# A change to a kernel

A Trainium2 kernel in raw Bass. Each change is traced through the code before it is run; then its result is given, and at the end why.

## The inputs

The reference program's inputs, by name, type and shape:

~~~text
L0_attn_h: float32 [32, 256, 128]
L0_attn_Wl: float32 [128, 128]
L0_attn_Wr: float32 [128, 128]
L0_attn_att_l: float32 [1, 16]
L0_attn_att_r: float32 [1, 16]
L0_attn_Wf: float32 [128, 128]
L0_attn_ln_gamma: float32 [128]
L0_attn_ln_beta: float32 [128]
L0_ffn_w_gate: float32 [352, 128]
L0_ffn_w_up: float32 [352, 128]
L0_ffn_w_down: float32 [128, 352]
L1_attn_Wqkv_w: float32 [384, 128]
L1_attn_Wqkv_b: float32 [384]
L1_attn_out_w: float32 [128, 128]
L1_attn_out_b: float32 [128]
L1_attn_distance_decay: float32 [1]
L1_ffn_wg: float32 [8, 128]
L1_ffn_bg: float32 [8]
L1_ffn_Wgate: float32 [8, 512, 128]
L1_ffn_Wup: float32 [8, 512, 128]
L1_ffn_Wdown: float32 [8, 128, 512]
~~~

## The kernel

This version passes the check below. Parts that the changes do not touch are left out, as marked.

~~~python
import concourse.bass as bass
from concourse import mybir
from contextlib import ExitStack
F32 = mybir.dt.float32
BF16 = mybir.dt.bfloat16
I32 = mybir.dt.int32
U32 = mybir.dt.uint32
ALU = mybir.AluOpType
ACT = mybir.ActivationFunctionType
X = mybir.AxisListType.X
P = 128
LN_EPS = 1e-5
BANK = 512
class Count:
    def __init__(self, sem):
        self.sem, self.base, self.n, self.per, self.rounds, self.it = sem, 0, 0, 0, 0, None
# ... lines 17 to 20 left out
        self.base, self.n, self.it, self.per, self.rounds = self.base + self.n, 0, it, per, rounds
    def leave(self):
        assert self.n == self.per, (self.sem, self.n, self.per)
        self.base, self.n, self.it = self.base + self.per * self.rounds, 0, None
# ... lines 25 to 27 left out
def build(nc, h, w_lr_t, att, wf_t, ln_gamma, ln_beta, w_gate_up, w_down, w_qkv_t, qk_bias, v_bias,
          w_out_t, out_bias, distance_decay, wg_t, bg, w_gate_t, w_up_t, w_down_t, out, stage=99, dbg=None):
    TOK, D = h.shape
    NT = TOK // P
    NB = NT // 2
    S = 2 * P
    H0, HD0 = 8, 16
    H1, HD1 = 16, 8
    FI = w_down.shape[1]
    BLK = 16
    NE = wg_t.shape[1]
    HID = w_gate_t.shape[2]
    HC = HID // P
    ctx = ExitStack()
    with ctx:
        def sb(name, shape, dt=F32):
            return ctx.enter_context(nc.sbuf_tensor(name, shape, dt))
        def sem(name):
            return ctx.enter_context(nc.semaphore(name))
        bank = [ctx.enter_context(nc.psum_tensor(f"bank{i}", [P, BANK], F32)) for i in range(8)]
        x = sb("x", [P, NT * D])
        y = sb("y", [P, (NT + 4) * D])
        ident = sb("ident", [P, P])
# ... lines 51 to 58 stand in the diff
        wdm = sb("wdm", [P, NE * HID])
        wqkv = sb("wqkv", [P, 3 * D])
# ... lines 61 to 63 left out
        ob = sb("ob", [P, D])
        wgt = sb("wgt", [P, NE])
        bgb = sb("bgb", [P, NE])
        dd = sb("dd", [P, 1])
        decay = sb("decay", [P, 2 * S])
# ... lines 69 to 74 stand in the diff
        def sbp(name, shape, dt=F32):
            return until_l1.enter_context(nc.sbuf_tensor(name, shape, dt))
        ones = sbp("ones", [P, P])
        stats = sbp("stats", [P, NT * 6])
        mean = sbp("mean", [P, NT])
# ... lines 80 to 87 stand in the diff
            done.mark(dve.tensor_tensor(ln_a[:, :], st6[:, :, 1], st6[:, :, 4], ALU.add))
            done.mark(dve.tensor_tensor(ln_b[:, :], st6[:, :, 1], st6[:, :, 4], ALU.subtract))
# ... lines 90 to 94 left out
            dve.scalar_tensor_tensor(ln_a[:, :], rstd[:, :], 1.0 / D, ln_b[:, :], ALU.mult,
                                     ALU.add).then_inc(var_ready, 1)
# ... lines 97 to 115 left out
        DC = -(-FI // P)
        DR = FI - (DC - 1) * P
# ... lines 118 to 141 left out
        def fp4_steps(dve, done, src, amax, scale, inv, t1, t2, dst, nblk, last=None):
# ... lines 143 to 306 left out
        CH = min(P, NB * H0)
# ... lines 308 to 520 left out
        with nc.Block() as block:
            @block.vector
            def _(dve):
# ... lines 524 to 543 left out
                def stage_b(r):
                    for j in range(FU):
                        dve.wait_ge(silu_ready, r * FU + j + 1)
                        for k in range(2):
                            ins = dve.tensor_tensor(hq[j][:, k * FI:(k + 1) * FI], sg[j][:, k * FI:(k + 1) * FI],
# ... lines 549 to 554 left out
                def stage_c(r):
                    for j in range(FU):
# ... lines 557 to 559 left out
                        for k in range(2):
                            ins = dve.tensor_tensor(v[:, k, :], v[:, k, :], bank[4 * j + 2 * k][:, DC * P:DC * P + D], ALU.add)
# ... lines 562 to 564 left out
                    for j in range(FU):
                        n = r * FU + j
                        for k in range(2):
                            ins = dve.bn_stats(stats[:, bass.ds((n * 2 + k) * 6, 6)], x[:, bass.ds((n * 2 + k) * D, D)])
# ... lines 569 to 588 left out
            def _(pool):
# ... lines 590 to 599 left out
                def hidden(r):
                    for j in range(FU):
                        fp4_finish(pool, r * FU + j, hq[j][:, :], HB, q1[j], q2[j], qs[j], fh_added, fh_sub, fh_quant)
# ... lines 603 to 608 left out
            def _(act):
                def tokens(r, first=False):
                    if not first:
                        act.wait_ge(ly_added, r * FU)
                    for j in range(FU):
                        for k in range(2):
                            t = (r * FU + j) * 2 + k
                            ins = act.activation(ly[j][:, k * D:(k + 1) * D], y[:, bass.ds(t * D, D)], ACT.Identity,
                                                 bias=mr2[:, bass.ds(t, 1)], scale=rstd2[:, bass.ds(t, 1)])
                        ins.then_inc(ly_ready, 1)
                    for j in range(FU):
                        act.wait_ge(xqT_ready, r * FU + j + 1)
                        for k in range(2):
                            ins = act.activation(xqT[j][:, k * P:(k + 1) * P], bank[4 * j + 2 * k][:, 0:P], ACT.Copy)
                        ins.then_inc(xqT_copied, 1)
                    for j in range(FU):
                        act.wait_ge(gu_ready, r * FU + j + 1)
                        for k in range(2):
                            ins = act.activation(sg[j][:, k * FI:(k + 1) * FI], bank[4 * j + 2 * k][:, 0:FI], ACT.Silu)
                        ins.then_inc(silu_ready, 1)
                def hidden(r):
                    for j in range(FU):
                        act.wait_ge(hqT_ready, r * FU + j + 1)
                        for k in range(2):
                            b = bank[4 * j + 2 * k]
                            o = k * DC * P
                            act.activation(hqT[j][:, o:o + (DC - 1) * P], b[:, 0:(DC - 1) * P], ACT.Copy)
                            ins = act.activation(hqT[j][0:DR, o + (DC - 1) * P:o + DC * P], b[0:DR, (DC - 1) * P:DC * P], ACT.Copy)
                        ins.then_inc(hqT_copied, 1)
# ... lines 638 to 645 left out
            def _(pe):
# ... lines 647 to 665 left out
                def hidden(r, last=False):
                    if not last:
                        pe.wait_ge(silu_ready, (r + 2) * FU)
                    for j in range(FU):
                        pe.wait_ge(fh_quant, r * FU + j + 1)
                        for k in range(2):
                            for c in range(DC):
                                m = P if c < DC - 1 else DR
                                mm = pe.transpose(bank[4 * j + 2 * k][0:m, c * P:(c + 1) * P],
                                                  hq[j][:, k * FI + c * P:k * FI + c * P + m], ident[:, :])
                        mm.then_inc(hqT_ready, 1)
                    for j in range(FU):
                        pe.wait_ge(hqT_copied, r * FU + j + 1)
                        for k in range(2):
                            for c in range(DC):
                                m = P if c < DC - 1 else DR
                                o = (k * DC + c) * P
                                mm = pe.matmul(bank[4 * j + 2 * k][:, DC * P:DC * P + D], hqT[j][0:m, o:o + P],
                                               wdn[0:m, c * D:(c + 1) * D], start=(c == 0), stop=(c == DC - 1))
                        mm.then_inc(ffn_ready, 1)
# ... lines 686 to 692 left out
        if stage == 2:
# ... lines 694 to 699 left out
            l0.close()
# ... lines 701 to 707 stand in the diff
        def sbr(name, shape, dt=F32):
            return rt.enter_context(nc.sbuf_tensor(name, shape, dt))
# ... lines 710 to 716 stand in the diff
        rev = sbr("rev", [P, NE])
        ebase_i = sbr("ebase_i", [P, NE], I32)
# ... lines 719 to 724 left out
        cnt = sbr("cnt", [P, NE])
        cnt_i = sbr("cnt_i", [P, NE], I32)
# ... lines 727 to 733 stand in the diff
        slotf = sbr("slotf", [P, NT])
        dist_i = sbr("dist_i", [P, 2 * S], I32)
        dist = sbr("dist", [P, 2 * S])
# ... lines 737 to 743 stand in the diff
            @block.sync
            def _(sp):
                for dst, src in ((wqkv[:, :], w_qkv_t), (wo[:, :], w_out_t), (qkb[:, :], qk_bias),
# ... lines 747 to 749 left out
                    sp.dma_start(dst, src).then_inc(w1_loaded[0], 16)
                for dst, src in ((wgm, w_gate_t), (wum, w_up_t), (wdm, w_down_t)):
# ... lines 752 to 758 stand in the diff
            def _(pool):
                pool.iota(revi[:, :], [[-1, NE]], base=NE, channel_multiplier=0).then_inc(iotas, 1)
                pool.iota(part_i[:, :], [[0, 1]], base=0, channel_multiplier=1).then_inc(iotas, 1)
# ... lines 762 to 783 stand in the diff
                    for j in range(RU):
# ... lines 785 to 787 left out
                act.activation(decay[:, :], dist[:, :], ACT.Exp, scale=-1.0).then_inc(dec_exp, 1)
# ... lines 789 to 791 left out
            def _(pe):
                pe.wait_ge(w1_loaded[0], 128)
# ... lines 794 to 813 left out
            def _(dve):
# ... lines 815 to 820 left out
                dve.sem_inc(lg_done, 1)
                with dve.Fori(0, RDS) as it:
                    for j in range(RU):
                        n = it * RU + j
                        norm_tiles(dve, n * 2, xnR_in[j])
                        norm_tiles(dve, n * 2, y[:, bass.ds(n * S, S)]).then_inc(rx_ready, 1)
                    for j in range(RU):
                        n = it * RU + j
                        dve.wait_ge(lg_ready, n + 1)
                        dve.tensor_tensor(by_e(lg[:, bass.ds(n * 2 * NE, 2 * NE)]), by_e(bank[4 + j][:, 0:2 * NE]),
                                          over_t(bgb[:, :], 2), ALU.add).then_inc(lg_done, 1)
                c = rt_c
                def then(*ins):
# ... lines 834 to 840 stand in the diff
                dve.wait_ge(w1_loaded[0], 128)
# ... lines 842 to 846 left out
                dve.wait_ge(lg_done, NB + 1)
# ... lines 848 to 885 left out
                then(dve.tensor_tensor(padrow[:, :], cnt[:, :], ebase[:, :], ALU.add),
                     dve.tensor_scalar(tl[:, :], cnt[:, :], float(P - 1), None, ALU.add))
                then(dve.tensor_scalar(padrow[:, :], padrow[:, :], part[:, 0:1], None, ALU.add),
# ... lines 889 to 895 stand in the diff
                    then(dve.tensor_copy(dst[:, 0:s], src[:, 0:s]),
                         dve.tensor_tensor(dst[:, s:NE], src[:, s:NE], src[:, 0:NE - s], ALU.add))
# ... lines 898 to 919 left out
        if stage == 25:
            dsem = sem("dsem")
            dbg2 = sb("dbg2", [P, D])
            with nc.Block() as block:
                @block.vector
                def _(dve):
                    dve.memset(dbg2[:, :], 0.0).then_inc(dsem, 1)
                    dve.wait_ge(dsem, 1)
                    dve.tensor_copy(dbg2[:, 0:min(D, 2 * TT)], table[:, 0:min(D, 2 * TT)]).then_inc(dsem, 1)
# ... lines 929 to 933 left out
            return
# ... lines 935 to 945 stand in the diff
                return n * NM + BEFORE.index(op)
            return MISC_OPS.index(op) + (3 if isinstance(n, int) and n == 0 and op in MISC_OPS[:3] else n * NM)
# ... lines 948 to 951 left out
        ma = ExitStack()
# ... lines 953 to 958 stand in the diff
        qst = [sbm(f"qst{j}", [KZ, H1 * S], BF16) for j in range(2)]
        kst = [sbm(f"kst{j}", [KZ, H1 * S], BF16) for j in range(2)]
        va = [sbm(f"va{j}", [P, 2 * H1 * VW]) for j in range(2)]
        sc = [sbm(f"sc{j}", [P, BANK]) for j in range(4)]
        pt = [sbm(f"pt{j}", [P, BANK]) for j in range(2 * HG)]
        rmx = sbm("rmx", [P, 4 * QT])
# ... lines 965 to 975 stand in the diff
        misc_full, misc_free = sem("m_misc_full"), sem("m_misc_free")
        gu_full, tanh_done, h_done = sem("m_gu"), sem("m_tanh"), sem("m_h")
        hT_full, hT_copied, yx_full, yx_copied = sem("m_hT"), sem("m_hT_copied"), sem("m_yx"), sem("m_yx_copied")
        dve_passed, pool_passed, sp_passed = sem("m_dve_passed"), sem("m_pool_passed"), sem("m_sp_passed")
        h_half, qk_ready = sem("m_h_half"), sem("m_qk_ready")
# ... lines 981 to 1002 stand in the diff
                def load_rows(i, t):
                    row = sp.value_load(table[0:1, bass.ds(t, 1)], min_val=0, max_val=DUMMY)
                    sp.dma_start(xr[i][:, :], x_rows[bass.ds(row, P), :]).then_inc(x_in[i], 16)
                def store_rows(i, t):
                    sp.dma_start(y_rows[bass.ds(t * P, P), :], yx[i][:, 0:D]).then_inc(y_out[i], 16)
                def stack(k, j):
                    sp.wait_ge(parts_done, k + 1)
                    sp.sem_inc(sp_passed, 1)
                    sp.dma_start(parts_dram[j].rearrange("p a s n -> p (a s n)"), qkp[:, :]).then_inc(parts_out, 16)
                    sp.wait_ge(parts_out, (k + 1) * 16)
                    sp.sem_inc(sp_passed, 1)
                    for r, (a, b) in enumerate(PAIRS):
                        for s, dst, part in ((0, qst[j], a), (1, kst[j], b)):
# ... lines 1016 to 1046 stand in the diff
                def op_prepare(op, j):
                    if op == "nT":
# ... lines 1049 to 1054 left out
                    else:
                        for k in range(2):
# ... lines 1057 to 1067 stand in the diff
                        for c in range(HC):
                            mm = pe.transpose(G_BANK[:, c * P:(c + 1) * P], hh[:, c * P:(c + 1) * P], ident[:, :])
                        mm.then_inc(hT_full, 1)
                    else:
                        pe.wait_ge(hT_copied, t + 1)
# ... lines 1073 to 1082 stand in the diff
                    pe.wait_ge(subbed, n * UNITS + s - LAG + 1 + EARLY)
                    pe.wait_ge(exped, n * UNITS + s - LAG - 1 + EARLY)
# ... lines 1085 to 1089 left out
                def values(m, g, j):
                    pe.wait_ge(exped, m * UNITS + (g + 1) * HG + EARLY)
# ... lines 1092 to 1099 left out
                def out_op(n, op):
                    pe.wait_ge(misc_free, use(n, op))
                    if op[:2] == "oT":
                        i = int(op[2:])
                        pe.wait_ge(ot_done, (n - (op in BEFORE)) * NHG + i + 2)
                    for k in range(QT):
                        if op[:2] == "oT":
                            mm = pe.transpose(misc[:, k * P:(k + 1) * P], ot[i % 2][:, k * P:(k + 1) * P], ident[:, :])
                        elif op == "aT":
                            mm = pe.transpose(misc[:, k * P:(k + 1) * P], at[:, k * D:(k + 1) * D], ident[:, :])
                        else:
# ... lines 1111 to 1117 stand in the diff
                    for s in range(UNITS):
                        pe.wait_ge(scored_max, n * UNITS + s - 1 + EARLY)
                        for i in range(QT):
                            mm = pe.matmul(S_BANK[s % 2][:, i * S:(i + 1) * S], qst[j][:, s * S + i * P:s * S + (i + 1) * P],
                                           kst[j][:, s * S:(s + 1) * S], start=True, stop=True)
# ... lines 1123 to 1128 stand in the diff
                        for op in SLOT_OPS.get(s, []):
                            if op in ("nT", "qk", "v"):
                                pe.wait_ge(misc_free, use(n, op))
# ... lines 1132 to 1145 stand in the diff
                for m, op in enumerate(("nT", "qk", "v")):
                    if m:
                        pe.wait_ge(misc_free, m)
# ... lines 1149 to 1157 stand in the diff
                    g = groups(NB, s, PV)
                    if g and s < PV:
                        values(g[0], g[1], (NB - 1) % 2)
# ... lines 1161 to 1170 stand in the diff
                    dst = {"nT": nT, "aT": atT}[op]
                    act.wait_ge(misc_full, m + 1)
                    act.activation(dst[:, :], misc[:, 0:S], ACT.Copy).then_inc(misc_free, 1)
                def split_a(k):
# ... lines 1175 to 1177 left out
                    act.activation(qkp[:, 0:2 * S], qk[:, :], ACT.Copy).then_inc(part1, 1)
                def split_b(k):
                    act.wait_ge(rest1, k + 1)
                    act.activation(qkp[:, 2 * S:4 * S], qk[:, :], ACT.Copy).then_inc(part2, 1)
                def tanh(t):
                    act.wait_ge(gu_full, t + 1)
                    act.activation(hh[:, :], G_BANK[:, :], ACT.Tanh, scale=0.5).then_inc(tanh_done, 1)
                def hidden_T(t):
                    act.wait_ge(hT_full, t + 1)
                    act.activation(hT[:, :], G_BANK[:, :], ACT.Copy).then_inc(hT_copied, 1)
                def exp(n, s):
                    u = (s - LAG) % UNITS
# ... lines 1190 to 1195 stand in the diff
                        if not (isinstance(m, int) and m == 0):
                            act.wait_ge(misc_full, use(m, "oT3") + 1 if g else m * NM)
# ... lines 1198 to 1231 stand in the diff
                    g = groups(NB, s, PV + 1)
                    if g and s < PV + 1:
# ... lines 1234 to 1242 stand in the diff
                    dve.wait_ge(misc_full, m + 1)
                    if not (isinstance(k, int) and k == 0):
                        dve.wait_ge(parts_done, k)
                    dve.tensor_tensor(qk[:, :].rearrange("p (s n) -> p s n", s=2), misc[:, :].rearrange("p (s n) -> p s n", s=2),
                                      qkb[:, :].unsqueeze(2).broadcast_to((P, 2, S)), ALU.add).then_inc(misc_free, 1)
                    dve.wait_ge(misc_free, m + 1)
                    dve.sem_inc(qk_ready, 1)
                def v_out(j, m):
                    dve.wait_ge(misc_full, m + 1)
                    for c in range(2):
                        ins = dve.tensor_tensor(va3(j)[:, c, :, 0:HD1], misc[:, c * D:(c + 1) * D].rearrange("p (h w) -> p h w", w=HD1),
                                                vb[:, :].rearrange("p (h w) -> p h w", w=HD1), ALU.add)
                    ins.then_inc(misc_free, 1)
                def norm_next(n):
                    dve.tensor_copy(nin[:, :], y[:, bass.ds(n * S, S)]).then_inc(n_copied, 1)
                def hidden(t):
                    dve.wait_ge(tanh_done, t + 1)
# ... lines 1260 to 1269 stand in the diff
                    dve.wait_ge(misc_full, u + 1)
                    dve.reciprocal(z, o[:, :, :, HD1]).then_inc(rz_done, 1)
# ... lines 1272 to 1275 left out
                def add_attention(m, u):
                    dve.wait_ge(misc_full, u + 1)
                    dve.wait_ge(ob_added, m + 1)
                    dve.tensor_tensor(x[:, bass.ds(m * S, S)], x[:, bass.ds(m * S, S)], misc[:, 0:S],
                                      ALU.add).then_inc(misc_free, 1)
                def out_op(n, op):
                    if op[:2] == "oT":
# ... lines 1283 to 1289 stand in the diff
                            m = n if s else n - 1
                            if first and (s == 0 or op in BEFORE):
                                continue
                            if op == "qk":
# ... lines 1294 to 1302 stand in the diff
                        dve.sem_inc(dve_passed, 1)
                        for i in range(QT):
                            q = (s % 4) * QT + i
                            ins = dve.tensor_tensor_reduce(sc[s % 4][:, i * S:(i + 1) * S], S_BANK[s % 2][:, i * S:(i + 1) * S],
# ... lines 1307 to 1317 stand in the diff
                dve.wait_ge(va_ones, 2)
                for j in range(2):
                    dve.memset(va3(j)[:, :, :, HD1:HD1 + 1], 1.0).then_inc(va_ones, 1)
                norm_next(0)
# ... lines 1322 to 1370 stand in the diff
        g1 = [fin.enter_context(nc.sbuf_tensor(f"g1_{i}", [P, D], F32)) for i in range(GB)]
# ... lines 1372 to 1374 left out
        with nc.Block() as block:
            @block.gpsimd
            def _(pool):
                for t in range(NT):
                    if t >= GB:
                        pool.wait_ge(added2, t - GB + 1)
                    for g, s in ((g1, back1), (g2, back2)):
                        pool.indirect_dma_start(g[t % GB][:, :], None, y_rows[:, :],
                                                bass.IndirectOffsetOnAxis(ap=s[:, t:t + 1], axis=0)).then_inc(gathered[t % GB], 16)
# ... lines 1384 to 1430 left out
def kernel(**inputs):
# ... lines 1432 to 1438 left out
    for name in _INS:
        a = _np.ascontiguousarray(laid[name])
        arrays[f"in_{name}_dram"] = a
        args.append(nc.dram_tensor(f"in_{name}_dram", a.shape, _mybir.dt.from_np(a.dtype), kind="ExternalInput").ap())
# ... lines 1443 to 1447 left out
~~~

## The check

Each version is built for the chip and then run in the instruction-level simulator with its race detector on. The run must end, and the outputs must be finite and agree with the reference within bounds. A version can fail by a data race, a semaphore race, a deadlock, NaN or inf, wrong values, a read of memory that it has not written, or a refusal by the build. The simulator fills memory that was never written with NaN and refuses most reads of bytes that still belong to an earlier tile.

## Change 1, to the kernel above

~~~diff
--- before.py
+++ after.py
@@ -51,8 +51,12 @@
         eps = sb("eps", [P, 1])
         RG = TOK + P
         TILES = (2 * TOK + NE * (P - 1)) // P
-        TAIL = -(-(TILES - 4 * NB) // 4)
-        TT = 4 * (NB + TAIL)
+        TPB = 5
+        MB = -(-TILES // TPB)
+        MB += 1 - MB % 2
+        FREE = NB - MB
+        assert FREE > 0 and FREE % 2 == 1
+        TT = TPB * (MB + 1)
         DUMMY = NE * RG
         wgm = sb("wgm", [P, NE * HID])
         wum = sb("wum", [P, NE * HID])
@@ -69,6 +73,9 @@
         w1 = sb("w1", [P, NT])
         w2 = sb("w2", [P, NT])
         table = sb("table", [P, 2 * TT], I32)
+        slot1 = sb("slot1", [P, NT], U32)
+        slot2 = sb("slot2", [P, NT], U32)
+        padrow_i = sb("padrow_i", [P, NE], U32)
         back1 = sb("back1", [P, NT], U32)
         back2 = sb("back2", [P, NT], U32)
         until_l1 = ExitStack()
@@ -80,8 +87,6 @@
         rstd = sbp("rstd", [P, NT])
         ln_a = sbp("ln_a", [P, NT])
         ln_b = sbp("ln_b", [P, NT])
-        slot1 = sbp("slot1", [P, NT], U32)
-        slot2 = sbp("slot2", [P, NT], U32)
         st6 = stats[:, :].rearrange("p (t s) -> p t s", s=6)
         def ln_finish(dve, done, var_ready, std_ready, n, mean=mean, rstd=rstd):
             dve.wait_ge(done.sem, done.value())
@@ -701,7 +706,7 @@
             return
         l0.close()
         x_rows = nc.dram_tensor("moe_x_rows", [DUMMY + P, D], F32).ap()
-        y_rows = nc.dram_tensor("moe_y_rows", [TT * P, D], F32).ap()
+        y_rows = nc.dram_tensor("moe_y_rows", [TPB * MB * P, D], F32).ap()
         parts_dram = nc.dram_tensor("qk_parts", [2, D, 3, 2, S], BF16).ap()
         w1_loaded = [sem(f"l1_loaded{i}") for i in range(2)]
         rt = ExitStack()
@@ -710,7 +715,7 @@
         xnR = [sbr(f"xnR{j}", [P, S]) for j in range(RU)]
         xnR_in = [sbr(f"xnR_in{j}", [P, S]) for j in range(RU)]
         tri = sbr("tri", [P, P])
-        zero_tile = sbr("zero_tile", [P, D])
+        zero_tile = y[:, NT * D:(NT + 1) * D]
         NL = NT * NE
         lg, lg2, oh1, oh2, u_, pre, cumA, cumB = (sbr(f"rt{i}", [P, NL]) for i in range(8))
         revi = sbr("revi", [P, NE], I32)
@@ -727,7 +732,6 @@
         tl = sbr("tl", [P, NE])
         ctA, ctB = sbr("ctA", [P, NE]), sbr("ctB", [P, NE])
         padrow = sbr("padrow", [P, NE])
-        padrow_i = sbr("padrow_i", [P, NE], U32)
         past = sbr("past", [P, TT * NE])
         past2 = sbr("past2", [P, TT * NE])
         et, first, trow, tcol = (sbr(f"tt{i}", [P, TT]) for i in range(4))
@@ -737,7 +741,7 @@
         iotas, tri_ready, zeroed = sem("iotas"), sem("tri_ready"), sem("zeroed")
         rx_ready, rxT_ready, rxT_copied, lg_ready = sem("r_x_ready"), sem("r_xT_ready"), sem("r_xT_copied"), sem("r_lg_ready")
         lg_done, dec_exp, gate_exp = sem("r_lg_done"), sem("dec_exp"), sem("gate_exp")
-        ranks_ready, route_done, scattered, pads_done = sem("ranks_ready"), sem("route_done"), sem("scattered"), sem("pads_done")
+        ranks_ready = sem("ranks_ready")
         rt_c = Count(sem("route_dve"))
         DIST_AT, MASK_AT, GAP_AT = 9, 21, 22
         with nc.Block() as block:
@@ -752,7 +756,7 @@
                     flat = src.rearrange("p e n -> p (e n)") if len(src.shape) == 3 else src.rearrange("p e c n -> p (e c n)")
                     sp.dma_start(dst[:, :], flat).then_inc(w1_loaded[1], 16)
                 sp.wait_ge(zeroed, 1)
-                sp.dma_start(x_rows[DUMMY:DUMMY + P, :], zero_tile[:, :]).then_inc(w1_loaded[1], 16)
+                sp.dma_start(x_rows[DUMMY:DUMMY + P, :], zero_tile).then_inc(w1_loaded[1], 16)
                 sp.wait_ge(w1_loaded[0], 128)
                 sp.wait_ge(w1_loaded[1], 64)
             @block.gpsimd
@@ -762,22 +766,11 @@
                 pool.iota(tno_i[:, :], [[1, TT]], base=0, channel_multiplier=0).then_inc(iotas, 1)
                 pool.iota(ebase_i[:, :], [[1, NE]], base=0, channel_multiplier=0).then_inc(iotas, 1)
                 pool.iota(dist_i[:, :], [[P, 2], [-1, S]], base=0, channel_multiplier=1).then_inc(iotas, 1)
-                pool.memset(zero_tile[:, :], 0.0).then_inc(zeroed, 1)
-                pool.memset(y[:, NT * D:(NT + 4) * D], 0.0).then_inc(iotas, 1)
+                pool.memset(y[:, NT * D:(NT + 4) * D], 0.0).then_inc(zeroed, 1)
                 pool.memset(tri[:, :], 1.0).then_inc(iotas, 1)
-                pool.wait_ge(iotas, 7)
+                pool.wait_ge(iotas, 6)
                 pool.affine_select(out=tri[:, :], in_=tri[:, :], compare_op=ALU.is_gt, fill=0.0, base=0,
                                    pattern=[[1, P]], channel_multiplier=-1).then_inc(tri_ready, 1)
-                pool.wait_ge(route_done, 1)
-                for t in range(NT):
-                    for s in (slot1, slot2):
-                        pool.indirect_dma_start(x_rows[:, :], bass.IndirectOffsetOnAxis(ap=s[:, t:t + 1], axis=0),
-                                                y[:, t * D:(t + 1) * D], None).then_inc(scattered, 16)
-                for e in range(NE):
-                    pool.indirect_dma_start(x_rows[:, :], bass.IndirectOffsetOnAxis(ap=padrow_i[:, e:e + 1], axis=0),
-                                            zero_tile[:, :], None).then_inc(pads_done, 16)
-                pool.wait_ge(scattered, 32 * NT)
-                pool.wait_ge(pads_done, 16 * NE)
             @block.scalar
             def _(act):
                 with act.Fori(0, RDS) as it:
@@ -834,7 +827,7 @@
                     for i in ins:
                         c.mark(i)
                     dve.wait_ge(c.sem, c.value())
-                dve.wait_ge(iotas, 7)
+                dve.wait_ge(iotas, 6)
                 then(dve.tensor_copy(rev[:, :], revi[:, :]), dve.tensor_copy(part[:, :], part_i[:, :]),
                      dve.tensor_copy(tno[:, :], tno_i[:, :]), dve.tensor_copy(ebase[:, :], ebase_i[:, :]),
                      dve.tensor_copy(dist[:, :], dist_i[:, :]))
@@ -889,7 +882,6 @@
                      dve.tensor_copy(cnt_i[:, :], tl[:, :]))
                 then(dve.tensor_copy(padrow_i[:, :], padrow[:, :]),
                      dve.tensor_scalar(cnt_i[:, :], cnt_i[:, :], P.bit_length() - 1, None, ALU.logical_shift_right))
-                dve.sem_inc(route_done, 1)
                 then(dve.tensor_copy(tl[:, :], cnt_i[:, :]))
                 src, dst, s = tl, ctA, 1
                 while s < NE:
@@ -935,11 +927,13 @@
         UNITS, QT, HG = H1, 2, 4
         NHG = H1 // HG
         LAG, PV = 2, 6
-        SLOT_OPS = {0: ["nT", "gu0"], 1: ["qk"], 2: ["hT0", "v"], 3: ["yx0", "oT3"], 4: ["aT", "gu1"], 5: ["pr"],
-                    6: ["hT1"], 7: ["yx1", "oT0"], 8: ["gu2"], 10: ["hT2"], 11: ["yx2", "oT1"], 12: ["gu3"],
-                    14: ["hT3"], 15: ["yx3", "oT2"]}
+        SLOT_OPS = {0: ["nT"], 1: ["qk"], 2: ["v"], 3: ["oT3"], 4: ["aT"], 5: ["pr"], 7: ["oT0"], 11: ["oT1"], 15: ["oT2"]}
+        TILE_OPS = {}
+        for i in range(TPB):
+            for op, s in (("yx", 3 * i + 3), ("hT", 3 * i + 2), ("gu", 3 * i)):
+                TILE_OPS.setdefault(s, []).append((op, i))
         BEFORE = ("oT3", "aT", "pr")
-        MISC_OPS = [op for s in range(UNITS) for op in SLOT_OPS.get(s, []) if op[:2] not in ("gu", "hT", "yx")]
+        MISC_OPS = [op for s in range(UNITS) for op in SLOT_OPS.get(s, [])]
         NM = len(MISC_OPS)
         def use(n, op):
             if isinstance(n, int) and n == NB:
@@ -953,6 +947,7 @@
         def sbm(name, shape, dt=F32):
             return ma.enter_context(nc.sbuf_tensor(name, shape, dt))
         nT = sbm("nT", [P, S])
+        atT = nT
         nin = sbm("nin", [P, S])
         qk = sbm("qk", [P, 2 * S])
         qkp = sbm("qkp", [P, 3 * 2 * S], BF16)
@@ -965,11 +960,10 @@
         ot = [sbm(f"ot{j}", [P, S]) for j in range(2)]
         rz = sbm("rz", [P, QT * HG])
         at = sbm("at", [P, QT * D])
-        atT = sbm("atT", [P, QT * D])
-        xr = [sbm(f"xr{i}", [P, D]) for i in range(4)]
+        xr = [sbm(f"xr{i}", [P, D]) for i in range(TPB)]
         hh = sbm("hh", [P, HID])
         hT = sbm("hT", [P, HID])
-        yx = [sbm(f"yx{i}", [P, 2 * D]) for i in range(4)]
+        yx = [sbm(f"yx{i}", [P, 2 * D]) for i in range(TPB)]
         S_BANK, T_BANK, G_BANK, U_BANK, misc, O_BANK = bank[0:2], bank[2:4], bank[4], bank[5], bank[6], bank[7]
         scores, scored_max, subbed = sem("m_scores"), sem("m_scored_max"), sem("m_subtracted")
         turned, exped, pv = sem("m_turned"), sem("m_exp"), sem("m_pv")
@@ -981,22 +975,29 @@
         rz_done, ob_added = sem("m_rz"), sem("m_ob_added")
         part1, rest1, part2, parts_done = sem("m_part1"), sem("m_rest1"), sem("m_part2"), sem("m_parts")
         parts_out, stacked, n_copied = sem("m_parts_out"), sem("m_stacked"), sem("m_n_copied")
-        x_in, y_out = [sem(f"m_x_in{i}") for i in range(4)], [sem(f"m_y_out{i}") for i in range(4)]
+        x_in, y_out = [sem(f"m_x_in{i}") for i in range(TPB)], [sem(f"m_y_out{i}") for i in range(TPB)]
+        scattered = sem("m_scattered")
         va_ones, ot_done, stack_zeroed = sem("m_va_ones"), sem("m_ot"), sem("m_stack_zeroed")
         EARLY = 4
-        NITM = NB // 2 - 1
         AFTER = PV - 1 + 2
         def va3(j):
             return va[j][:, :].rearrange("p (c h w) -> p c h w", c=2, w=VW)
         def groups(n, s, at_slot):
             k = s - at_slot + (UNITS if s < at_slot else 0)
             return ((n if s >= at_slot else n - 1), k // HG) if k % HG == 0 else None
-        def batches(eng, body):
-            for j in range(2):
-                body(j, j)
-            with eng.Fori(0, NITM) as it:
+        def batches(eng, body, between):
+            body(0, 0, False)
+            if FREE > 1:
+                with eng.Fori(0, (FREE - 1) // 2) as it:
+                    for j in range(2):
+                        body(it * 2 + 1 + j, 1 - j, False)
+            between()
+            body(FREE, FREE % 2, True)
+            with eng.Fori(0, (MB - 1) // 2) as it:
                 for j in range(2):
-                    body(it * 2 + 2 + j, j)
+                    body(it * 2 + FREE + 1 + j, (FREE + 1 + j) % 2, True)
+        def tile(n, i):
+            return (n - FREE) * TPB + i
         with nc.Block() as block:
             @block.sync
             def _(sp):
@@ -1016,31 +1017,31 @@
                             sp.dma_start(dst[r * HD1:(r + 1) * HD1, :].rearrange("d (h n) -> d h n", n=S),
                                          parts_dram[j].rearrange("(h d) a s n -> a s d h n", d=HD1)[part, s])\
                               .then_inc(stacked, 16)
-                def body(n, j):
+                def body(n, j, tiles):
                     sp.wait_ge(scores, n * UNITS + 1)
                     sp.sem_inc(sp_passed, 1)
                     stack(n + 1, 1 - j)
-                    for i in range(4):
-                        sp.wait_ge(yx_full, n * 4 + i + 1)
-                        sp.sem_inc(sp_passed, 1)
-                        load_rows(i, n * 4 + 4 + i)
-                        sp.wait_ge(yx_copied, n * 4 + i + 2)
-                        sp.sem_inc(sp_passed, 1)
-                        store_rows(i, n * 4 + i)
-                for i in range(4):
+                    if tiles:
+                        for i in range(TPB):
+                            t = tile(n, i)
+                            sp.wait_ge(yx_full, t + 1)
+                            sp.sem_inc(sp_passed, 1)
+                            load_rows(i, t + TPB)
+                            sp.wait_ge(yx_copied, t + 2)
+                            sp.sem_inc(sp_passed, 1)
+                            store_rows(i, t)
+                def first_tiles():
+                    sp.wait_ge(scattered, (2 * NT + NE) * 16)
+                    for i in range(TPB):
+                        load_rows(i, i)
+                for i in range(TPB):
                     sp.sem_inc(y_out[i], 16)
-                    load_rows(i, i)
                 sp.wait_ge(stack_zeroed, 4)
                 stack(0, 0)
-                batches(sp, body)
-                for t in range(4 * NB, TT):
-                    if t + 4 < TT:
-                        sp.wait_ge(yx_full, t + 1)
-                        load_rows(t % 4, t + 4)
-                    sp.wait_ge(yx_copied, t + 2)
-                    store_rows(t % 4, t)
-                for i in range(4):
-                    sp.wait_ge(y_out[i], TT // 4 * 16 + 16)
+                batches(sp, body, first_tiles)
+                for i in range(TPB):
+                    sp.wait_ge(y_out[i], MB * 16 + 16)
+                    sp.wait_ge(x_in[i], (MB + 1) * 16)
                 sp.wait_ge(stacked, (NB + 1) * 16 * 2 * len(PAIRS))
             @block.tensor
             def _(pe):
@@ -1057,11 +1058,12 @@
                             mm = pe.matmul(misc[:, k * D:(k + 1) * D], nT[:, k * P:(k + 1) * P], wqkv[:, 2 * D:3 * D],
                                            start=True, stop=True)
                     mm.then_inc(misc_full, 1)
-                def op_expert(op, i, t, col, more=True):
+                def op_expert(op, i, n, col):
+                    t = tile(n, i)
                     if op == "gu":
                         pe.wait_ge(yx_copied, t + 1)
                         for b, w in ((G_BANK, wgm), (U_BANK, wum)):
-                            mm = pe.matmul(b[:, :], yx[(i - 1) % 4][:, D:2 * D], w[:, bass.ds(col, HID)], start=True, stop=True)
+                            mm = pe.matmul(b[:, :], yx[(i - 1) % TPB][:, D:2 * D], w[:, bass.ds(col, HID)], start=True, stop=True)
                         mm.then_inc(gu_full, 1)
                     elif op == "hT":
                         pe.wait_ge(h_done, t + 1)
@@ -1073,10 +1075,8 @@
                         for c in range(HC):
                             mm = pe.matmul(U_BANK[:, 0:D], hT[:, c * P:(c + 1) * P], wdm[:, bass.ds(col + c * D, D)],
                                            start=(c == 0), stop=(c == HC - 1))
-                        if more:
-                            pe.wait_ge(x_in[(i + 1) % 4], (t + 1) // 4 * 16 + 16 if isinstance(t, int) else
-                                       (t - i) * 4 + (16 if i < 3 else 32))
-                            mm = pe.transpose(U_BANK[:, D:2 * D], xr[(i + 1) % 4][:, :], ident[:, :])
+                        pe.wait_ge(x_in[(i + 1) % TPB], (n - FREE) * 16 + (16 if i < TPB - 1 else 32))
+                        mm = pe.transpose(U_BANK[:, D:2 * D], xr[(i + 1) % TPB][:, :], ident[:, :])
                         mm.then_inc(yx_full, 1)
                 def turn(n, s):
                     u = (s - LAG) % UNITS
@@ -1111,7 +1111,7 @@
                             mm = pe.matmul(misc[:, k * D:(k + 1) * D], atT[:, k * P:(k + 1) * P], wo[:, :],
                                            start=True, stop=True)
                     mm.then_inc(misc_full, 1)
-                def body(n, j):
+                def body(n, j, tiles):
                     first = isinstance(n, int) and n == 0
                     col = {}
                     pe.wait_ge(stacked, (n + 1) * 16 * 2 * len(PAIRS))
@@ -1123,6 +1123,10 @@
                         mm.then_inc(scores, 1)
                         if s >= LAG or not first:
                             turn(n, s)
+                        steps = TILE_OPS.get(s, []) if tiles else []
+                        for op, i in steps:
+                            if op == "yx":
+                                op_expert(op, i, n, col[i])
                         g = groups(n, s, PV)
                         if g and not (first and s < PV):
                             values(g[0], g[1], j if s >= PV else 1 - j)
@@ -1132,14 +1136,17 @@
                                 if op == "nT":
                                     pe.wait_ge(n_copied, n + 2)
                                 op_prepare(op, 1 - j)
-                            elif op[:2] in ("gu", "hT", "yx"):
-                                i = int(op[2:])
-                                if op[:2] == "gu":
-                                    col[i] = pe.value_load(table[0:1, bass.ds(TT + n * 4 + i, 1)], min_val=0,
-                                                           max_val=(NE - 1) * HID)
-                                op_expert(op[:2], i, n * 4 + i, col[i])
                             elif not (first and op in BEFORE):
                                 out_op(n, op)
+                        for op, i in steps:
+                            if op == "gu":
+                                col[i] = pe.value_load(table[0:1, bass.ds(TT + tile(n, i), 1)], min_val=0,
+                                                       max_val=(NE - 1) * HID)
+                            if op != "yx":
+                                op_expert(op, i, n, col[i])
+                def first_tile():
+                    pe.wait_ge(x_in[0], 16)
+                    pe.transpose(U_BANK[:, D:2 * D], xr[0][:, :], ident[:, :]).then_inc(yx_full, 1)
                 pe.sem_inc(scores, 1)
                 pe.sem_inc(turned, EARLY)
                 pe.sem_inc(pv, 2)
@@ -1149,9 +1156,7 @@
                     else:
                         pe.wait_ge(n_copied, 1)
                     op_prepare(op, 0)
-                pe.wait_ge(x_in[0], 16)
-                pe.transpose(U_BANK[:, D:2 * D], xr[0][:, :], ident[:, :]).then_inc(yx_full, 1)
-                batches(pe, body)
+                batches(pe, body, first_tile)
                 for s in range(AFTER):
                     if s < LAG:
                         turn(NB, s)
@@ -1161,10 +1166,6 @@
                     for op in SLOT_OPS.get(s, []):
                         if op in BEFORE:
                             out_op(NB, op)
-                for t in range(4 * NB, TT):
-                    col = pe.value_load(table[0:1, TT + t:TT + t + 1], min_val=0, max_val=(NE - 1) * HID)
-                    for op in ("gu", "hT", "yx"):
-                        op_expert(op, t % 4, t, col, more=t + 1 < TT)
             @block.scalar
             def _(act):
                 def evacuate(op, m):
@@ -1190,6 +1191,13 @@
                     act.wait_ge(turned, n * UNITS + s - LAG + 1 + EARLY)
                     act.wait_ge(pv, n * NHG + (s - LAG) // HG - 1 + 2)
                     act.activation(pt[u % (2 * HG)][:, :], T_BANK[u % 2][:, :], ACT.Exp, scale=-1.0).then_inc(exped, 1)
+                def subtract(n, s):
+                    act.wait_ge(scored_max, n * UNITS + s + 1 + EARLY)
+                    for i in range(QT):
+                        q = (s % 4) * QT + i
+                        ins = act.activation(sc[s % 4][:, i * S:(i + 1) * S], sc[s % 4][:, i * S:(i + 1) * S],
+                                             ACT.Identity, scale=-1.0, bias=rmx[:, q:q + 1])
+                    ins.then_inc(subbed, 1)
                 def outputs(m, g):
                     act.wait_ge(pv, m * NHG + g + 1 + 2)
                     if g < 2:
@@ -1198,34 +1206,36 @@
                     else:
                         act.wait_ge(misc_full, use(m, f"oT{g - 2}") + 1)
                     act.activation(ot[g % 2][:, :], O_BANK[:, (g % 2) * S:(g % 2 + 1) * S], ACT.Copy).then_inc(ot_done, 1)
-                def body(n, j):
+                def body(n, j, tiles):
                     first = isinstance(n, int) and n == 0
                     for s in range(UNITS):
                         for op in SLOT_OPS.get((s - 1) % UNITS, []):
                             m = n if s else n - 1
-                            if first and (s == 0 or op in BEFORE):
-                                continue
-                            if op[:2] == "gu":
-                                tanh(m * 4 + int(op[2:]))
-                            elif op[:2] == "hT":
-                                hidden_T(m * 4 + int(op[2:]))
-                            elif op in ("nT", "aT"):
+                            if op in ("nT", "aT") and not (first and op in BEFORE):
                                 evacuate(op, use(m, op))
+                        for op, i in (TILE_OPS.get(s - 1, []) if tiles else []):
+                            if op == "gu":
+                                tanh(tile(n, i))
+                            elif op == "hT":
+                                hidden_T(tile(n, i))
                         g = groups(n, s, PV + 1)
                         if g and not (first and s < PV + 1):
                             outputs(*g)
                         if s >= LAG or not first:
                             exp(n, s)
+                        if not tiles:
+                            subtract(n, s)
                         if s == 2:
                             split_a(n + 1)
                         if s == 4:
                             split_b(n + 1)
                 act.sem_inc(exped, EARLY)
+                act.sem_inc(subbed, EARLY)
                 act.sem_inc(ot_done, 1)
                 evacuate("nT", 0)
                 split_a(0)
                 split_b(0)
-                batches(act, body)
+                batches(act, body, lambda: None)
                 for s in range(AFTER):
                     if "aT" in SLOT_OPS.get(s - 1, []):
                         evacuate("aT", use(NB, "aT"))
@@ -1234,9 +1244,6 @@
                         outputs(*g)
                     if s < LAG:
                         exp(NB, s)
-                for t in range(4 * NB, TT):
-                    tanh(t)
-                    hidden_T(t)
             @block.vector
             def _(dve):
                 def qk_out(k, m):
@@ -1260,10 +1267,19 @@
                     dve.scalar_tensor_tensor(hh[:, :], hh[:, :], 1.0, G_BANK[:, :], ALU.add, ALU.mult).then_inc(h_half, 1)
                     dve.wait_ge(h_half, t + 1)
                     dve.scalar_tensor_tensor(hh[:, :], hh[:, :], 0.5, U_BANK[:, :], ALU.mult, ALU.mult).then_inc(h_done, 1)
-                def yx_copy(i, t, cols=2 * D):
-                    dve.wait_ge(yx_full, t + 2)
-                    dve.wait_ge(y_out[i], (t - i) * 4 + 16)
-                    dve.tensor_copy(yx[i][:, 0:cols], U_BANK[:, 0:cols]).then_inc(yx_copied, 1)
+                def yx_copy(i, n):
+                    dve.wait_ge(yx_full, tile(n, i) + 2)
+                    dve.wait_ge(y_out[i], (n - FREE) * 16 + 16)
+                    dve.tensor_copy(yx[i][:, :], U_BANK[:, 0:2 * D]).then_inc(yx_copied, 1)
+                def first_tile():
+                    dve.wait_ge(yx_full, 1)
+                    dve.tensor_copy(yx[TPB - 1][:, D:2 * D], U_BANK[:, D:2 * D]).then_inc(yx_copied, 1)
+                def rest_a(k):
+                    dve.wait_ge(part1, k + 1)
+                    dve.tensor_tensor(qk[:, :], qk[:, :], qkp[:, 0:2 * S], ALU.subtract).then_inc(rest1, 1)
+                def rest_b(k):
+                    dve.wait_ge(part2, k + 1)
+                    dve.tensor_tensor(qkp[:, 4 * S:6 * S], qk[:, :], qkp[:, 2 * S:4 * S], ALU.subtract).then_inc(parts_done, 1)
                 def normalise(m, i, u):
                     o = misc[:, 0:QT * P].rearrange("p (k h w) -> p k h w", k=QT, w=VW)
                     z = rz[:, :].rearrange("p (k h) -> p k h", k=QT)
@@ -1283,7 +1299,7 @@
                         normalise(n - (op in BEFORE), int(op[2:]), use(n, op))
                     elif op == "pr":
                         add_attention(n - 1, use(n, op))
-                def body(n, j):
+                def body(n, j, tiles):
                     first = isinstance(n, int) and n == 0
                     for s in range(UNITS):
                         for op in SLOT_OPS.get((s - 1) % UNITS, []):
@@ -1294,9 +1310,7 @@
                                 qk_out(m + 1, use(m, op))
                             elif op == "v":
                                 v_out(1 - j, use(m, op))
-                            elif op[:2] == "yx":
-                                yx_copy(int(op[2:]), m * 4 + int(op[2:]))
-                            elif op not in ("nT", "aT") and op[:2] not in ("gu", "hT"):
+                            else:
                                 out_op(m, op)
                         dve.wait_ge(scores, n * UNITS + s + 2)
                         dve.wait_ge(turned, n * UNITS + s - 3 + EARLY)
@@ -1307,11 +1321,22 @@
                                                            decay[:, i * S:(i + 1) * S], 1.0, -3.0e38,
                                                            ALU.mult, ALU.max, rmx[:, q:q + 1])
                         ins.then_inc(scored_max, 1)
-                        for op in SLOT_OPS.get(s - 1, []):
-                            if op[:2] == "gu":
-                                hidden(n * 4 + int(op[2:]))
+                        if tiles:
+                            for op, i in TILE_OPS.get(s, []):
+                                if op == "yx":
+                                    yx_copy(i, n)
+                            for op, i in TILE_OPS.get(s - 1, []):
+                                if op == "gu":
+                                    hidden(tile(n, i))
+                        if s == 3:
+                            rest_a(n + 1)
+                        if s == 5:
+                            rest_b(n + 1)
                         if s == 8:
                             norm_next(n + 2)
+                        if s == 13:
+                            v = x[:, bass.ds(n * S, S)].rearrange("p (k d) -> p k d", d=D)
+                            dve.tensor_tensor(v, v, ob[:, :].unsqueeze(1).broadcast_to((P, 2, D)), ALU.add).then_inc(ob_added, 1)
                 dve.sem_inc(scored_max, EARLY)
                 for j in range(2):
                     dve.memset(va3(j)[:, :, :, HD1:VW], 0.0).then_inc(va_ones, 1)
@@ -1322,49 +1347,38 @@
                 qk_out(0, 1)
                 norm_next(1)
                 v_out(0, 2)
-                dve.wait_ge(yx_full, 1)
-                dve.tensor_copy(yx[3][:, D:2 * D], U_BANK[:, D:2 * D]).then_inc(yx_copied, 1)
-                batches(dve, body)
+                rest_a(0)
+                rest_b(0)
+                batches(dve, body, first_tile)
                 for op in SLOT_OPS[UNITS - 1]:
-                    if op[:2] == "yx":
-                        yx_copy(int(op[2:]), (NB - 1) * 4 + int(op[2:]))
-                    else:
-                        out_op(NB - 1, op)
+                    out_op(NB - 1, op)
                 for op in BEFORE:
                     out_op(NB, op)
-                for t in range(4 * NB, TT):
-                    hidden(t)
-                    yx_copy(t % 4, t, 2 * D if t + 1 < TT else D)
             @block.gpsimd
             def _(pool):
-                def rest_a(k):
-                    pool.wait_ge(part1, k + 1)
-                    pool.tensor_tensor(qk[:, :], qk[:, :], qkp[:, 0:2 * S], ALU.subtract).then_inc(rest1, 1)
-                def rest_b(k):
-                    pool.wait_ge(part2, k + 1)
-                    pool.tensor_tensor(qkp[:, 4 * S:6 * S], qk[:, :], qkp[:, 2 * S:4 * S], ALU.subtract).then_inc(parts_done, 1)
-                def body(n, j):
-                    for s in range(UNITS):
-                        pool.wait_ge(scored_max, n * UNITS + s + 1 + EARLY)
-                        pool.sem_inc(pool_passed, 1)
-                        for i in range(QT):
-                            q = (s % 4) * QT + i
-                            ins = pool.tensor_scalar(sc[s % 4][:, i * S:(i + 1) * S], sc[s % 4][:, i * S:(i + 1) * S],
-                                                     -1.0, rmx[:, q:q + 1], ALU.mult, ALU.add)
-                        ins.then_inc(subbed, 1)
-                        if s == 2:
-                            rest_a(n + 1)
-                        if s == 4:
-                            rest_b(n + 1)
-                        if s == 8:
-                            v = x[:, bass.ds(n * S, S)].rearrange("p (k d) -> p k d", d=D)
-                            pool.tensor_tensor(v, v, ob[:, :].unsqueeze(1).broadcast_to((P, 2, D)), ALU.add).then_inc(ob_added, 1)
-                pool.sem_inc(subbed, EARLY)
+                def body(n, j, tiles):
+                    if tiles:
+                        for s in range(UNITS):
+                            pool.wait_ge(scored_max, n * UNITS + s + 1 + EARLY)
+                            pool.sem_inc(pool_passed, 1)
+                            for i in range(QT):
+                                q = (s % 4) * QT + i
+                                ins = pool.tensor_scalar(sc[s % 4][:, i * S:(i + 1) * S], sc[s % 4][:, i * S:(i + 1) * S],
+                                                         -1.0, rmx[:, q:q + 1], ALU.mult, ALU.add)
+                            ins.then_inc(subbed, 1)
                 for st in (*qst, *kst):
                     pool.memset(st[:, :].bitcast(U32), 0).then_inc(stack_zeroed, 1)
-                rest_a(0)
-                rest_b(0)
-                batches(pool, body)
+                for t in range(NT):
+                    for s in (slot1, slot2):
+                        pool.indirect_dma_start(x_rows[:, :], bass.IndirectOffsetOnAxis(ap=s[:, t:t + 1], axis=0),
+                                                y[:, t * D:(t + 1) * D], None).then_inc(scattered, 16)
+                for e in range(NE):
+                    pool.indirect_dma_start(x_rows[:, :], bass.IndirectOffsetOnAxis(ap=padrow_i[:, e:e + 1], axis=0),
+                                            zero_tile, None).then_inc(scattered, 16)
+                body(FREE, FREE % 2, True)
+                with pool.Fori(0, (MB - 1) // 2) as it:
+                    for j in range(2):
+                        body(it * 2 + FREE + 1 + j, (FREE + 1 + j) % 2, True)
         ma.close()
         fin = ExitStack()
         GB = 8
~~~

### Trace

1. Hunks in order.
   - Constants: `TPB = 5`, odd `MB`, `FREE = NB - MB` (odd), `TT = TPB*(MB+1)`.
   - `slot1`, `slot2`, `padrow_i` move to the outer scope; `y_rows` has `TPB*MB*P` rows; `zero_tile` becomes a slice of `y`.
   - `iotas` target goes 7 to 6; the scatters leave the routing block, and `route_done` goes.
   - Slot table splits into `SLOT_OPS` and `TILE_OPS`; `atT = nT`; five `xr`, `yx`, `x_in`, `y_out`; new `scattered`.
   - `batches` has a tile-free phase, a `between`, then a tile phase.
   - SP, PE, ACT, DVE bodies take `tiles`. ACT gains `subtract` (writes `sc`, increments `subbed`), DVE takes `rest_a`, `rest_b` and the `ob` add, Pool scatters and subtracts only in tile batches.

2. Are the iota counts right? Five iotas plus the `tri` memset make 6. The `y` pad memset increments `zeroed`, and SP waits for it before its DMA from `zero_tile`. DVE later reads pads in `norm_next(n + 2)`, up to `(NB+2)*S = (NT+4)*D` for D = P. SP's waits on `zeroed` and on `w1_loaded[1]` reaching 64 stand before the block ends. The count holds.

3. Batch arithmetic: n = 0; then 1..FREE-1 with buffers 1, 0, ...; then FREE (odd, buffer 1); then FREE+1 with buffer 0. The total is 1 + (FREE-1) + 1 + (MB-1) = NB, and parity agrees with n % 2 throughout. Tiles run 0..5*MB-1; loads reach 5*MB+4 = TT-1, inside the table. Stores reach row tile 5*MB-1, inside `y_rows`. Per slot there are MB+1 loads and MB stores, so `(MB + 1) * 16` and `MB * 16 + 16` (with the 16 seeded) are met.

4. Scatter: `slot1`, `slot2` and `padrow_i` are written by DVE in the routing block and now outlive it. The source `y` is only read in the attention block. SP waits for `scattered >= (2*NT + NE)*16`, the full sum of all issued DMAs, before `load_rows`. The Trainium skill's DMA page says only the full count shows that everything landed; the full count is what is waited on.

5. Does `atT = nT` collide? PE reads `nT` for qk and v (slots 1, 2). ACT overwrites it after `misc_full` from the slot-4 transpose. The TensorE page says matmuls complete in program order, so v's reads are over. `pr` waits on `misc_free` including the aT evacuation, and the next nT transpose follows `pr` on PE. Closed by `act.wait_ge(misc_full, m + 1)`.

6. Tile steps. `TILE_OPS[3]` is yx0, gu1. PE's gu1 waits `yx_copied >= 2`: one from `first_tile`, one from DVE's slot-3 `yx_copy(0)`, which needs PE's yx0 issued earlier in slot 3. Last tile: gu4 slot 12, hT4 slot 14, `hidden_T` at ACT slot 15, yx4 at PE slot 15. `x_in[0]` for yx4 asks 32 in the first tile batch, met by SP's load of tile 5 once `yx_full >= 1`. No cycle.

7. Residual split: ACT `split_a` at slot 2, DVE `rest_a` at 3, ACT `split_b` at 4, DVE `rest_b` at 5. ACT's exp at slot 4 needs unit 2 turned, hence unit 2 subtracted, which ACT did at slot 2. No cycle here.

8. `subbed` now has two producers: ACT for batches below FREE, Pool from FREE on. Can Pool's first increment overtake ACT's last? Take FREE = 1. ACT seeds 4; subtracts of units 0..15 bring it to 20. Pool's first takes unit 16, after `pool.wait_ge(scored_max, 16 + 0 + 1 + 4)` = 21. Pool has no wait on `subbed` or on ACT.

9. What does unit 16's maximum require? DVE needs `scores >= 18` (PE issued unit 16) and `turned >= 16 - 3 + 4 = 17`, units up to 12. Before that it does oT2, whose chain is PE's oT2 in slot 15, needing `ot_done >= 4`, from ACT's `outputs(0, 2)` at ACT slot 15. That call stands before ACT's `exp(0, 15)` and `subtract(0, 15)`. It therefore covers the subtract of unit 14, but not 15.

10. What does PE need before scoring unit 16? In slot 15, `turn` waits `subbed >= 15 - 2 + 1 + 4 = 18`, unit 13. Then come `first_tile` (waits only on `x_in[0]`), `stacked >= 2*16*2*len(PAIRS)` (parts from slots 2 to 5), and `scored_max >= 19`. None requires unit 15 subtracted. DVE's `first_tile` waits on `yx_full`, and ACT's `between` is empty.

11. A schedule follows. `subbed` is 19 (units 0..14); ACT is still in `exp(0, 15)` or the subtract of unit 15. DVE finishes unit 16, `scored_max` is 21, and Pool subtracts into `sc[0]` and raises `subbed` to 20. PE's slot-0 turn (unit 14) waits for 19 and is satisfied. Its slot-1 turn, unit 15, waits `16 + 1 - 2 + 1 + 4 = 20`. That is met by Pool's increment for unit 16, while `sc[3]` is still being written by ACT.

12. Does anything else close it? The `sc` reuse wait for unit 16 concerns `sc[0]`, unit 12. DVE's unit-17 work comes after PE's slot-0 turn, too late. Timing probably lets ACT finish first, as Pool's path passes PE and DVE, but no wait establishes that. For FREE above 1 the same numbers hold shifted by 16 per batch. Ordering of the two producers' increments is missing on every size.

13. `misc_free` also has two producers, ACT and DVE, but each is gated by a `misc_full` value that PE issues only after the previous `misc_free`, so those are serialised. `subbed` has no such gate at the handover.

14. Weighing: addressing, counts and aliasing close. The handover of `subbed` leaves ACT's last increment and Pool's first unordered, and PE's wait for unit 15 can be met by either. The unordered access to `sc[3]` is a consequence of that wait. The forecast is that the race detector reports a semaphore race on `subbed` as tile batches begin.

Verdict before the run: it fails with a semaphore race (chance of passing: 8 in 100).

### Result

The version failed with a semaphore race.

~~~text
SemaphoreRace: PE (I-4156) waits for semaphore $173 m_subtracted >= 84, which can be met by Activation (I-6325) (incremented it to 84) and also by Pool (I-8394) (incremented it to 85): on hardware the wait may pass after either.
~~~

## Trying a fix

Steps 8 to 11 found this. The wait for 84 is PE's turn of unit 79, with `FREE` = 5; Activation's 84 is `subtract(4, 15)`, and Pool's 85 is unit 80. Pool must wait for Activation's last increment before its first.

~~~diff
--- before.py
+++ after.py
@@ -1376,4 +1376,5 @@
                     pool.indirect_dma_start(x_rows[:, :], bass.IndirectOffsetOnAxis(ap=padrow_i[:, e:e + 1], axis=0),
                                             zero_tile, None).then_inc(scattered, 16)
+                pool.wait_ge(subbed, FREE * UNITS + EARLY)
                 body(FREE, FREE % 2, True)
                 with pool.Fori(0, (MB - 1) // 2) as it:
~~~

Before Pool's first increment, `subbed` can reach 84 only through Activation's seed of 4 and its 80 subtracts. Pool's 85 then follows every increment that PE's wait counts. Activation's subtracts need DVE, PE and its own earlier work, never Pool's, so the new wait closes no cycle. The main risk is a second fault in the reordered tile steps or the scatter, hidden until now because the run stopped here. Chance of passing: 84 in 100.

The patched version passed the check.

The pass confirms the cure: Pool's first increment now follows ACT's last; no chip ran it. It gives up the overlap of Pool's first subtract with ACT's last. The forecast's "never Pool's" is false: SP's first stacking, which the scores need, waits for Pool's memsets through `sp.wait_ge(stack_zeroed, 4)`. Those memsets stand before the new wait, so no cycle closes.

## Why change 1 failed

The message gives the rule: a wait that either of two unordered increments can meet is refused. In the passing kernel Pool alone incremented `subbed`, seed included, in queue order. A chip could be harmed (not run): the Trainium skill's overview says engines run in parallel, synchronised only through semaphores. PE could then likely transpose `sc[3]` while ACT writes it; the transpose lines are left out.

The trace in hindsight. The verdict before the run was right. Step 8 decided it by asking whether Pool's first increment could overtake ACT's last; steps 9 to 11 followed the indirect chain through DVE and PE to the exact wait. The value 20 in step 11, for FREE = 1, becomes 20 + 4*16 = 84 for FREE = 5. The timing remark in step 12 was a guess; the run agrees with it, since ACT came first. That PE's turn reads `sc[3]` rests partly on left-out lines. The pass of the patched version, which adds one wait, settles for the simulator the doubts about the iota counts, scatter, `atT` alias, tile steps and `misc_free`.

To carry over. When the producer of a counting semaphore changes from one engine to another between phases, check that the new producer's first increment is ordered after the old one's last, or else after every wait that it could help to meet too early; a chain through other engines may cover all but the final unit.
